# A change to a kernel

A Trainium2 kernel in raw Bass. Each change is traced through the code before it is run; then its result is given, and at the end why.

## The inputs

From the reference program:

~~~python
kernel_name = 'mk_gnn_resnorm_d2_gnn_r8_336cfc'
_drawn_inputs = setup_inputs
def setup_inputs(seed: int=0):
    np.random.seed(seed)
    _w = jnp.asarray
    def _rec_inputs():
        import jax
        import jax.numpy as jnp
        _gk = jax.random.key(seed)
        x = -0.000202 + 1 * jax.random.normal(jax.random.fold_in(_gk, 1), (12500, 64), jnp.float32)
        src = jax.random.randint(jax.random.fold_in(_gk, 2), (400000,), 0, 12500, jnp.int32)
        dst = jnp.minimum((12500 * jax.random.uniform(jax.random.fold_in(_gk, 3), (400000,)) ** 2.0).astype(jnp.int32), 99999)
        _o = jnp.argsort(dst, stable=True)
        src = src[_o]
        dst = dst[_o]
        edge_attr_64 = -2.25437e-05 + 0.999858 * jax.random.normal(jax.random.fold_in(_gk, 12), (400000, 64), jnp.float32)
        edge_type_32 = jax.random.randint(jax.random.fold_in(_gk, 13), (400000,), 0, 32, jnp.int32)
        return (x, src, dst, edge_attr_64, edge_type_32)
    x, src, dst, edge_attr_64, edge_type_32 = _rec_inputs()
    def _L0_gnn_setup():
        import jax, jax.numpy as jnp
        import numpy as np
        NEG_SLOPE = 0.01
        N, E, D, R = (12500, 125000, 64, 32)
        key = jax.random.key(seed)
        ks = jax.random.split(key, 8)
        return {'nfeat': jax.random.normal(ks[0], (N, D), dtype=jnp.float32), 'efeat': jax.random.normal(ks[1], (E, D), dtype=jnp.float32), 'src': jax.random.randint(ks[2], (E,), 0, N, dtype=jnp.int32), 'dst': jax.random.randint(ks[3], (E,), 0, N, dtype=jnp.int32), 'etype': jax.random.randint(ks[4], (E,), 0, R, dtype=jnp.int32), 'relation_weight': jax.random.normal(ks[5], (R, D, D), dtype=jnp.float32) * 0.05, 'res_w1': jax.random.normal(ks[6], (D, D), dtype=jnp.float32) * 0.05, 'res_w2': jax.random.normal(ks[7], (D, D), dtype=jnp.float32) * 0.05}
    _L0_gnn_all = _L0_gnn_setup()
    _L0_gnn_in = {k: v for k, v in _L0_gnn_all.items() if k in ('relation_weight', 'res_w1', 'res_w2')}
    del _L0_gnn_all
    def _L1_gnn_setup():
        import jax, jax.numpy as jnp
        import numpy as np
        key = jax.random.key(seed)
        k1, k2, k3 = jax.random.split(key, 3)
        N_SRC, N_DST, E, D = (12500, 12500, 200000, 64)
        h = jax.random.normal(k1, (N_SRC, D), dtype=jnp.float32)
        src_idx = jax.random.randint(k2, (E,), 0, N_SRC, dtype=jnp.int32)
        dst_idx = jax.random.randint(k3, (E,), 0, N_DST, dtype=jnp.int32)
        return {'h': h, 'src_idx': src_idx, 'dst_idx': dst_idx, 'num_src': N_SRC, 'num_dst': N_DST}
    _L1_gnn_all = _L1_gnn_setup()
    _L1_gnn_in = {k: v for k, v in _L1_gnn_all.items() if k in ()}
    del _L1_gnn_all
    return {'x': x, 'src': src, 'dst': dst, 'edge_attr_64': edge_attr_64, 'edge_type_32': edge_type_32, 'L0_gnn_relation_weight': _L0_gnn_in['relation_weight'], 'L0_gnn_res_w1': _L0_gnn_in['res_w1'], 'L0_gnn_res_w2': _L0_gnn_in['res_w2']}
def setup_inputs(seed=0):
    import zlib
    import numpy as np
    out = dict(_drawn_inputs(seed))
    spreads = {}
    factors = {}
    for name, (base, spread) in spreads.items():
        noise = np.random.default_rng([zlib.crc32(name.encode()), seed]).standard_normal(out[name].shape)
        drawn = base * np.exp(spread * noise) if base else spread * noise
        out[name] = jnp.asarray(drawn.astype(out[name].dtype))
    for name, factor in factors.items():
        out[name] = (out[name] * factor).astype(out[name].dtype)
    return out
~~~

## The kernel

This version passes the check below. Parts that the changes do not touch are left out, as marked.

~~~python
import concourse.bass as bass
from concourse import mybir
from contextlib import ExitStack
F32 = mybir.dt.float32
BF16 = mybir.dt.bfloat16
I32 = mybir.dt.int32
U8 = mybir.dt.uint8
ALU = mybir.AluOpType
ACT = mybir.ActivationFunctionType
AX = mybir.AxisListType
P = 128
N, E, D, R = 12500, 400000, 64, 32
T = E // P
G = 25
CHUNKS = T // G
PAIRS = CHUNKS // 2
NB = -(-N // P)
NPAD = NB * P
TAILROWS = N - (NB - 1) * P
GB = 7
GROUPS = NB // GB
PB = 2 * GB
W = D + 1
RW = D + 2
BIG = 1.0e30
EPS = 1.0e-5
SLOPE = 0.01
PAIR_ROWS = R // 2
VECS = 3
KEYS = 4 * R
MT = 5 * G
FAR = 55
TPP = (CHUNKS - FAR) // 5
TILES = P * TPP
WINDOWS = NPAD // 4
STEPS = TILES - 1 + N // 4
K = 15
PER = 6
BLOCKS = PER * FAR
UC = -(-(BLOCKS * K + 1) // P)
KSLOTS, WSLOTS = 4, 3
ALL_TILES = E // MT
# ... lines 43 to 49 stand in the diff
assert PLACES % 2 == 1 and ALL_TILES * MT == E and ALL_TILES % P == 0
assert KEYS == P and BLOCKS * K >= STEPS and FAR % 5 == 0 and FAR % 2 == 1 and PER % 2 == 0 and PER % WSLOTS == 0
def later(count):
    return not (isinstance(count, int) and count == 0)
def in_rows(v, rows, n):
    flat = v if len(v.shape) == 2 else v.rearrange("p w t -> p (w t)")
    return flat[:, 0:rows * (1 + n)].rearrange("p (w t) -> p w t", t=1 + n)
class Steps:
    def __init__(self, engine, sem):
        self.engine, self.sem, self.base, self.n = engine, sem, 0, 0
    def at(self, base):
        self.base, self.n = base, 0
    def then(self, instruction):
        self.n += 1
        instruction.then_inc(self.sem, 1)
        self.engine.wait_ge(self.sem, self.base + self.n)
def node_gathers(pool, pool_past, link_sem, idx, rows, rows_in, table):
    def gather(g, s):
        pool.wait_ge(link_sem, g + 1)
        pool.sem_inc(pool_past, 1)
        for b in range(GB):
            pool.indirect_dma_start(out=rows[:, s, b, :], out_offset=None, in_=table,
                                    in_offset=bass.IndirectOffsetOnAxis(ap=idx[:, s, b:b + 1], axis=0)).then_inc(rows_in[s], 16)
    with pool.Fori(0, GROUPS // 2) as i:
        gather(2 * i, 0)
        gather(2 * i + 1, 1)
def wide_of(v, n=D):
    return v.unsqueeze(2).to_broadcast([P, v.shape[1], n])
def attention_nodes(nc, sb, ps, sem, res_w1, res_w2, x, xs, ident, iota_row, pool_past, node_end, valid, key, tail,
                    count_s, sums0, yf):
    with ExitStack() as c:
        DEEP = 4
        landed = sb(c, "landed_n", [P, DEEP, GB, RW])
        rows = sb(c, "rows_n", [P, PB, RW])
        mask = sb(c, "mask_n", [P, GROUPS // 2, PB * P])
        shifted = sb(c, "shifted_n", [P, GROUPS // 2])
        carry = sb(c, "carry_n", [P, PB, RW])
        carry_max = sb(c, "carry_max", [P, PB])
        no_edge = sb(c, "no_edge", [P, NB])
        ex_in = sb(c, "ex_in_n", [P, 2, PB])
        most = sb(c, "most", [P, PB])
        both = sb(c, "both", [P, PB, 2, D])
        bothT = sb(c, "bothT", [P, 2, GB, P])
        part = sb(c, "part", [P, 2, PB, D])
        z = sb(c, "z", [P, PB, D])
        sq = sb(c, "sq", [P, PB, D])
        eps = sb(c, "eps", [P, 1])
        spare = sb(c, "spare", [P, 2])
        rstd = sb(c, "rstd", [P, PB])
        w_raw = sb(c, "w_raw", [D, 2, D])
        wT = sb(c, "wT", [P, D])
        BANK = 512
        ps_c = ps(c, "ps_c", [P, 2, BANK])
        ps_t = [ps(c, f"ps_t{k}", [P, 4, P]) for k in range(2)]
        ps_o = [ps(c, f"ps_o{k}", [P, 2, BANK]) for k in range(2)]
        ps_w = ps_c[:, 0, 0:D]
        ex = ps_t[1][:, 3, 0:2 * PB].rearrange("p (k b) -> p k b", k=2)
        den = ps_t[1][:, 3, 2 * PB:3 * PB]
        stat = ps_o[1][:, 1, GB * D:GB * D + 4 * PB].rearrange("p (k b) -> p k b", k=4)
        def by_group(v, n):
            return v.rearrange("p (s b) d -> p s b d", s=n)
        def wide_by_group(v, n, width):
            return v.rearrange("p (s b) -> p s b", s=n).unsqueeze(3).to_broadcast([P, n, GB, width])
        def in_banks(v, n, width):
            return v[:, 0:n, 0:GB * width].rearrange("p s (b d) -> p s b d", d=width)
        rows_in = [sem(c, f"rows_in{s}") for s in range(DEEP)]
        rows_ready = sem(c, "rows_ready_n")
        vstep, w_in = sem(c, "vstep_n"), sem(c, "w_in_n")
        mask_ready, carry_mm, carry_ready = sem(c, "mask_ready"), sem(c, "carry_mm"), sem(c, "carry_ready")
        ex_arg, ex_done, eps_ready = sem(c, "ex_arg_n"), sem(c, "ex_done_n"), sem(c, "eps_ready")
        both_ready, both_t, bothT_ready = sem(c, "both_ready"), sem(c, "both_t"), sem(c, "bothT_ready")
        prod, part_ready = sem(c, "prod"), sem(c, "part_ready")
        centred, sq_ready = sem(c, "centred"), sem(c, "sq_ready")
        var_ready, std_ready, y_ready = sem(c, "var_ready"), sem(c, "std_ready"), sem(c, "y_ready")
        w_mm, w_ready = sem(c, "w_mm"), sem(c, "w_ready")
        sqrt_set, exp_set = sem(c, "sqrt_set"), sem(c, "exp_set")
        rstd_ready, xs_done = sem(c, "rstd_ready"), sem(c, "xs_done")
        x_pad, x_in = sem(c, "x_pad_n"), sem(c, "x_in_n")
        pairs = GROUPS // 2
        turns = ((0, 1),) + tuple((g, 2) for g in range(1, GROUPS - 1, 2)) + ((GROUPS - 1, 1),)
# ... lines 130 to 133 left out
        with nc.Block() as block:
# ... lines 135 to 153 left out
            def _(dve):
# ... lines 155 to 191 left out
                def residual(i, g, n):
# ... lines 193 to 202 left out
                    link.then(nc.vector.tensor_reduce(stat[:, 0, 0:nb], z_n, AX.X, ALU.add))
                    link.then(nc.vector.tensor_scalar(stat[:, 0, 0:nb], stat[:, 0, 0:nb], 1.0 / D, None, ALU.mult))
                    nc.vector.tensor_tensor(z_n, z_n, wide_of(stat[:, 0, 0:nb]), ALU.subtract).then_inc(centred, 1)
                def variance(i, g, n):
                    nb = n * GB
                    dve.wait_ge(sq_ready, i + 1)
                    nc.vector.tensor_reduce(stat[:, 1, 0:nb], sq[:, 0:nb, :], AX.X, ALU.add).then_inc(var_ready, 1)
                def normed(i, g, n):
# ... lines 211 to 215 left out
                    nc.vector.tensor_tensor(yf[:, at, :], z[:, 0:nb, :], wide_of(stat[:, 1, 0:nb]), ALU.mult).then_inc(y_ready, 1)
# ... lines 217 to 343 left out
def mean_nodes(nc, sb, ps, sem, xs, iota_row, pool_past, node_end, valid, key, tail, count_d, sums1, out):
    with ExitStack() as c:
# ... lines 346 to 362 left out
        with nc.Block() as block:
# ... lines 364 to 376 left out
                sp.dma_start(out[(NB - 1) * P:N, :], y[0:TAILROWS, 1, GB - 1, :]).then_inc(y_out[1], 16)
                sp.wait_ge(y_out[0], 16 * (GROUPS // 2))
                sp.wait_ge(y_out[1], 16 * (GROUPS // 2 + 1))
            @block.gpsimd
            def _(pool):
                node_gathers(pool, pool_past, staged, idx, rows, rows_in, sums1)
            @block.vector
            def _(dve):
                link = Steps(dve, vstep)
                SETUP, PER_PAIR = 2, 2 * 8
                def stage(g, s):
                    nc.vector.tensor_copy(idx[:, s, :], node_end[:, bass.ds(g * GB, GB)]).then_inc(staged, 1)
                nc.vector.memset(eps[:, :], EPS).then_inc(eps_ready, 1)
                link.then(nc.vector.tensor_copy(shifted[:, :], key[:, :]))
                stage(0, 0)
                stage(1, 1)
                link.then(nc.vector.tensor_copy(ps_valid[:, :], valid[:, :]))
                def masks(g, s, i, last):
                    nc.vector.tensor_scalar(mask[:, s, :], iota_row[:, 0:GB * P], shifted[:, 0:1], None, ALU.is_equal).then_inc(mask_ready, 1)
                    dve.wait_ge(mask_ready, g + 1)
                    link.then(nc.vector.tensor_scalar(shifted[:, :], shifted[:, :], float(-GB * P), None, ALU.add))
                def residual(g, s, i, last):
                    at = bass.ds(g * GB, GB)
                    dve.wait_ge(rows_in[s], 16 * GB * (i + 1))
                    link.then(nc.vector.tensor_tensor(z[:, s, :, :], rows[:, s, :, :], wide_of(ps_valid[:, at]), ALU.mult))
                    if not last:
                        stage(g + 2, s)
                    dve.wait_ge(carry_mm, g + 1)
                    zp = ps_c[s][:, :, :]
                    link.then(nc.vector.tensor_tensor(zp, z[:, s, :, :], zp, ALU.add))
                    link.then(nc.vector.tensor_tensor(zp, zp, wide_of(count_d[:, at]), ALU.mult))
                    link.then(nc.vector.tensor_tensor(zp, zp, xs[:, at, :], ALU.add))
                    link.then(nc.vector.tensor_reduce(stat[:, s, 0, :], zp, AX.X, ALU.add))
                    link.then(nc.vector.tensor_scalar(stat[:, s, 0, :], stat[:, s, 0, :], 1.0 / D, None, ALU.mult))
                    nc.vector.tensor_tensor(zp, zp, wide_of(stat[:, s, 0, :]), ALU.subtract).then_inc(centred, 1)
                def variance(g, s, i, last):
                    dve.wait_ge(sq_ready, g + 1)
                    nc.vector.tensor_reduce(stat[:, s, 1, :], sq[:, s, :, :], AX.X, ALU.add).then_inc(var_ready, 1)
                def normed(g, s, i, last):
                    dve.wait_ge(std_ready, g + 1)
                    link.then(nc.vector.reciprocal(stat[:, s, 3, :], stat[:, s, 2, :]))
                    if later(i):
                        dve.wait_ge(y_out[s], 16 * i)
                    nc.vector.tensor_tensor(y[:, s, :, :], ps_c[s][:, :, :], wide_of(stat[:, s, 3, :]), ALU.mult).then_inc(y_ready, 1)
                def pair(i, last):
                    link.at(SETUP + PER_PAIR * i)
                    for step in (masks, residual, variance, normed):
                        step(2 * i, 0, i, last)
                        step(2 * i + 1, 1, i, last)
                    assert link.n == PER_PAIR, link.n
                pair(0, False)
                with dve.Fori(1, GROUPS // 2 - 1) as i:
                    pair(i, False)
                pair(GROUPS // 2 - 1, True)
            @block.scalar
            def _(act):
                act.wait_ge(eps_ready, 1)
                def squares(g, s):
                    act.wait_ge(centred, g + 1)
                    nc.scalar.activation(sq[:, s, :, :], ps_c[s][:, :, :], ACT.Square).then_inc(sq_ready, 1)
                def deviations(g, s):
                    act.wait_ge(var_ready, g + 1)
                    nc.scalar.activation(stat[:, s, 2, :], stat[:, s, 1, :], ACT.Sqrt, bias=eps[:, 0:1], scale=1.0 / D).then_inc(std_ready, 1)
                with act.Fori(0, GROUPS // 2) as i:
                    for step in (squares, deviations):
                        step(2 * i, 0)
                        step(2 * i + 1, 1)
            @block.tensor
            def _(pe):
                def carries(g, s):
                    pe.wait_ge(mask_ready, g + 1)
                    for b in range(GB):
                        last = nc.tensor.matmul(ps_c[s][:, b, :], mask[:, s, b * P:(b + 1) * P], tail[:, 0:D], start=True, stop=True)
                    last.then_inc(carry_mm, 1)
                with pe.Fori(0, GROUPS // 2) as i:
                    carries(2 * i, 0)
                    carries(2 * i + 1, 1)
def neighbour_sums(nc, sb, ps, sem, src, dst, yf, iota_row, ident, upto, ones, pool_past, head_place, key, tail,
                   tile_rows, place_list, sums1):
    with ExitStack() as c:
# ... lines 457 to 463 stand in the diff
        high_key = sb(c, "high_key", [P, 2, MT], BF16)
        keys = sb(c, "keys_t", [P, 2, 2, P], BF16)
        now = sb(c, "now", [P, PLACES], I32)
        was = sb(c, "was", [P, PLACES], I32)
        nxt = sb(c, "nxt", [P, PLACES], I32)
        place_no = sb(c, "place_no", [P, PLACES])
        node_of = sb(c, "node_of", [P, PLACES])
        same = sb(c, "same_p", [P, PLACES])
        sum_t = sb(c, "sum_t", [P, 2, D])
        run = sb(c, "run_p", [P, 2, D])
        small = sb(c, "small_p", [P, 2])
        low_i = sb(c, "low_i", [P, ALL_TILES // P], I32)
        high_i = sb(c, "high_i", [P, ALL_TILES // P], I32)
        marks = sb(c, "marks_p", [P, PLACES])
        all_p = sb(c, "all_p", [P, PLACES])
        cum = sb(c, "cum_p", [P, PLACES])
        cum_rows = sb(c, "cum_rows", [P, P], I32)
        zeros = sb(c, "zeros_p", [1, 16], I32)
        TILE_OF = ALL_TILES // P
        HALF_ROW = (MT + 1) // 2
        flat = columns[:, 1, :, :].rearrange("p u h -> p (u h)")
        whole = columns[:, 0, :, :].rearrange("p u h -> p (u h)")
        src_i = whole[:, 0:2 * TILE_OF * MT].bitcast(I32)
# ... lines 487 to 493 stand in the diff
        ps_s = [ps(c, f"ps_s{k}", [P, BANK]) for k in range(2)]
        ps_k = [ps(c, f"ps_k{k}", [P, BANK]) for k in range(2)]
        ps_m = ps_u[0][:, 0, 0:3 * P].rearrange("p (k j) -> p k j", k=3)
        ps_list = ps_u[0][0:PLACES, 0, 3 * P:4 * P]
        src_in, list_out, list_in = sem(c, "src_in"), sem(c, "list_out"), sem(c, "list_in")
        table_out, table_dst = sem(c, "table_out"), sem(c, "table_dst")
        iota_ready, zero_ready, hots_ready = sem(c, "iota_ready_p"), sem(c, "zero_ready"), sem(c, "hots_ready_p")
        packed_ready, plan_mm, marks_ready = sem(c, "packed_ready"), sem(c, "plan_mm"), sem(c, "marks_ready_p")
        cum_ready, vstep, place_ready = sem(c, "cum_ready_p"), sem(c, "vstep_p"), sem(c, "place_ready")
        part_ready, rest_ready = sem(c, "part_ready_p"), sem(c, "rest_ready")
        row_in = [sem(c, f"row_in{s}") for s in range(2)]
        key_ready, key_mm, keys_ready = sem(c, "key_ready"), sem(c, "key_mm"), sem(c, "keys_ready_p")
        hot_ready, unit_mm, unit_taken = sem(c, "hot_ready"), sem(c, "unit_mm"), sem(c, "unit_taken")
        sum_mm, run_ready, run_out = sem(c, "sum_mm"), sem(c, "run_ready_p"), sem(c, "run_out")
        pe_past = sem(c, "pe_past_p")
        tile_view = tile_rows.rearrange("(p k) w -> p k w", k=TILE_OF)
        sums_v = sums1.rearrange("(p j) d -> p j d", p=P)
        with nc.Block() as block:
            @block.sync
            def _(sp):
                sp.dma_start(src_i, src.rearrange("(p t) -> p t", p=P)).then_inc(src_in, 16)
                sp.dma_start(tile_rows[:, 2 * HALF_ROW:ROW].bitcast(I32), dst.rearrange("(t e) -> t e", e=MT)).then_inc(table_dst, 16)
                sp.wait_ge(zero_ready, 1)
                sp.dma_start(place_list[0:16].unsqueeze(0), zeros[:, :]).then_inc(list_out, 16)
                sp.dma_start(place_list[16 + P * PLACES:].unsqueeze(0), zeros[:, :]).then_inc(list_out, 16)
                sp.wait_ge(packed_ready, 1)
                sp.dma_start(tile_view[:, :, 0:2 * HALF_ROW], packed[:, :, :, :].rearrange("p k a e -> p k (a e)").bitcast(F32)).then_inc(table_out, 16)
                sp.wait_ge(cum_ready, 2)
                sp.dma_start(place_list[16:16 + P * PLACES].rearrange("(c p) -> c p", p=P), cum_rows[0:PLACES, :]).then_inc(list_out, 16)
                sp.wait_ge(list_out, 48)
                for to, at in ((now, 16), (was, 15), (nxt, 17)):
                    sp.dma_start(to[:, :], place_list[at:at + P * PLACES].rearrange("(p j) -> p j", p=P)).then_inc(list_in, 16)
                sp.wait_ge(run_ready, 1)
                sp.dma_start(sums_v[:, 0:1, :], run[:, 1:2, :]).then_inc(run_out, 16)
                for j in range(1, PLACES, 2):
                    sp.wait_ge(run_ready, j + 2)
                    sp.dma_start(sums_v[:, j:j + 2, :], run[:, :, :]).then_inc(run_out, 16)
                sp.wait_ge(run_out, 16 * (1 + PLACES // 2))
            @block.gpsimd
            def _(pool):
                pool.iota(place_no[:, :], [[1, PLACES]], base=0, channel_multiplier=PLACES,
                          allow_small_or_imprecise_dtypes=True).then_inc(iota_ready, 1)
                pool.wait_ge(list_in, 48)
                pool.sem_inc(pool_past, 1)
                pool.wait_ge(table_out, 16)
                pool.sem_inc(pool_past, 1)
                pool.wait_ge(table_dst, 16)
                pool.sem_inc(pool_past, 1)
                for j in range(PLACES):
                    if j >= 2:
                        pool.wait_ge(key_mm, j - 1)
                        pool.sem_inc(pool_past, 1)
                    pool.indirect_dma_start(out=rows[:, j % 2, :], out_offset=None, in_=tile_rows,
                                            in_offset=bass.IndirectOffsetOnAxis(ap=now[:, j:j + 1], axis=0)).then_inc(row_in[j % 2], 16)
            @block.vector
            def _(dve):
                link = Steps(dve, vstep)
                nc.vector.memset(zeros[:, :], 0).then_inc(zero_ready, 1)
                nc.vector.tensor_copy(iota_two[:, :, :], iota_row[:, 0:P].unsqueeze(2).to_broadcast([P, P, 2]))
                nc.vector.tensor_copy(ident_b[:, :], ident[:, :])
                nc.vector.tensor_scalar(low_i[:, :], head_place[:, :], P - 1, None, ALU.bitwise_and)
                link.then(nc.vector.tensor_scalar(high_i[:, :], head_place[:, :], 7, None, ALU.logical_shift_right))
                nc.vector.tensor_tensor(place_l, iota_row[:, 0:P].unsqueeze(1).to_broadcast([P, TILE_OF, P]),
                                        low_i[:, :].unsqueeze(2).to_broadcast([P, TILE_OF, P]), ALU.is_equal)
                nc.vector.tensor_tensor(place_h, iota_row[:, 0:PLACES].unsqueeze(1).to_broadcast([P, TILE_OF, PLACES]),
                                        high_i[:, :].unsqueeze(2).to_broadcast([P, TILE_OF, PLACES]), ALU.is_equal).then_inc(hots_ready, 1)
                dve.wait_ge(src_in, 16)
                by_tile = src_i.rearrange("p (k e) -> p k e", e=MT)
                digits = digit.rearrange("p (k e) -> p k e", e=MT)
                link.then(nc.vector.tensor_scalar(digits, by_tile, LOW - 1, None, ALU.bitwise_and))
                dve.wait_ge(plan_mm, 1)
                nc.vector.tensor_copy(marks[:, :], ps_m[:, 0, 0:PLACES]).then_inc(marks_ready, 1)
                link.then(nc.vector.tensor_copy(packed[:, :, 0, 0:MT], digits))
                dve.wait_ge(plan_mm, 2)
                link.then(nc.vector.tensor_copy(all_p[:, :], ps_m[:, 2, 0:PLACES]))
                link.then(nc.vector.tensor_tensor_scan(cum[:, :], ones[:, 0:PLACES], all_p[:, :], 0.0, ALU.mult, ALU.add))
                link.then(nc.vector.tensor_tensor(cum[:, :], cum[:, :], all_p[:, :], ALU.subtract))
                nc.vector.tensor_tensor(cum[:, :], cum[:, :], ps_m[:, 1, 0:PLACES], ALU.add).then_inc(cum_ready, 1)
                link.then(nc.vector.tensor_scalar(digits, by_tile, 7, None, ALU.logical_shift_right))
                dve.wait_ge(plan_mm, 3)
                nc.vector.tensor_copy(cum_rows[0:PLACES, :], ps_list).then_inc(cum_ready, 1)
                nc.vector.memset(packed[:, :, :, MT:], 0.0)
                nc.vector.tensor_scalar(packed[:, :, 1, 0:MT], digits, 1.0, None, ALU.add).then_inc(packed_ready, 1)
                dve.wait_ge(part_ready, 1)
                nc.vector.tensor_tensor(yf[:, :, :], yf[:, :, :], parts[:, :, 0, :], ALU.subtract).then_inc(rest_ready, 1)
                dve.wait_ge(list_in, 48)
                dve.wait_ge(iota_ready, 1)
                nc.vector.tensor_tensor(same[:, :], now[:, :], was[:, :], ALU.subtract)
                link.then(nc.vector.tensor_tensor(node_of[:, :], place_no[:, :], now[:, :], ALU.subtract))
                nc.vector.tensor_tensor(small[:, 0:1], nxt[:, PLACES - 1:PLACES], now[:, PLACES - 1:PLACES], ALU.subtract)
                link.then(nc.vector.tensor_scalar(small[:, 1:2], node_of[:, PLACES - 1:PLACES], 5.0, None, ALU.add))
                link.then(nc.vector.tensor_tensor(small[:, 1:2], small[:, 1:2], small[:, 0:1], ALU.mult))
                nc.vector.tensor_scalar(key[:, :], small[:, 1:2], -5.0, None, ALU.add)
                link.then(nc.vector.memset(run[:, 0, :], 0.0))
                def high_keys(j):
                    s = j % 2
                    row = rows[:, s, :]
                    dve.wait_ge(row_in[s], 16 * (j // 2 + 1))
                    nc.vector.scalar_tensor_tensor(out=high_key[:, s, :], in0=row[:, 2 * HALF_ROW:ROW].bitcast(I32), scalar=node_of[:, j:j + 1],
                                                   in1=row[:, HALF_ROW:2 * HALF_ROW].bitcast(BF16)[:, 0:MT], op0=ALU.is_equal,
                                                   op1=ALU.mult).then_inc(key_ready, 1)
                def hots(j, q):
                    n, s, b = QUARTS * j + q, j % 2, q % 2
                    if q == 0:
                        dve.wait_ge(keys_ready, j + 1)
                    if n >= 2:
                        dve.wait_ge(unit_mm, UNITS // QUARTS * (n - 1))
                    for v, (to, first, wide) in enumerate(((hot_l, 0, LOW), (hot_h, 1, NB))):
                        of = keys[0:MT, s, v, q * QU:(q + 1) * QU].rearrange("e (u w) -> e u w", w=2)
                        hot = nc.vector.tensor_tensor(to[0:MT, b, :, :, :],
                                                      iota_two[0:MT, first:first + wide, :].unsqueeze(1).to_broadcast([MT, QU // 2, wide, 2]),
                                                      of.unsqueeze(2).to_broadcast([MT, QU // 2, wide, 2]), ALU.is_equal)
                    hot.then_inc(hot_ready, 1)
# ... lines 607 to 615 stand in the diff
                        dve.wait_ge(run_out, 16 * (j // 2 + 1))
                    nc.vector.scalar_tensor_tensor(out=run[:, slot, :], in0=run[:, 1 - slot, :], scalar=same[:, j:j + 1],
                                                   in1=sum_t[:, 1, :], op0=ALU.mult, op1=ALU.add).then_inc(run_ready, 1)
                high_keys(0)
                dve.wait_ge(part_ready, 2)
                nc.vector.tensor_tensor(parts[:, :, 2, :], yf[:, :, :], parts[:, :, 1, :], ALU.subtract).then_inc(rest_ready, 1)
                for j in range(PLACES):
                    if j + 1 < PLACES:
                        high_keys(j + 1)
                    for q in range(QUARTS):
                        hots(j, q)
                    if j >= 2:
                        combine(j - 2)
                combine(PLACES - 2)
                combine(PLACES - 1)
                dve.wait_ge(run_ready, PLACES)
                nc.vector.tensor_copy(tail[:, 0:D], run[:, 1, :])
            @block.scalar
            def _(act):
                nc.scalar.copy(parts[:, :, 0, :], yf[:, :, :]).then_inc(part_ready, 1)
                act.wait_ge(rest_ready, 1)
                nc.scalar.copy(parts[:, :, 1, :], yf[:, :, :]).then_inc(part_ready, 1)
                def take_keys(j):
                    act.wait_ge(key_mm, j + 1)
                    nc.scalar.copy(keys[0:MT, j % 2, :, :], ps_k[j % 2][0:MT, 0:2 * P].rearrange("e (v u) -> e v u", v=2)).then_inc(keys_ready, 1)
                take_keys(0)
                for j in range(PLACES):
                    if j + 1 < PLACES:
                        take_keys(j + 1)
                    for i in range(UNITS):
                        n = UNITS * j + i
                        if j >= 2 and i == 0:
                            act.wait_ge(sum_mm, j - 1)
                        if j == 0 and i == 0:
                            act.wait_ge(table_out, 16)
                        act.wait_ge(unit_mm, n + 1)
                        nc.scalar.copy(columns[:, j % 2, i * UU:(i + 1) * UU, :].rearrange("p (b u) h -> p b (u h)", b=UB),
                                       ps_u[n % 2][:, :, 0:UU // UB * NB]).then_inc(unit_taken, 1)
            @block.tensor
            def _(pe):
                pe.wait_ge(hots_ready, 1)
                for k in range(TILE_OF):
                    last = nc.tensor.matmul(ps_m[:, 0, 0:PLACES], place_l[:, k, :], place_h[:, k, :], start=k == 0, stop=k == TILE_OF - 1)
                last.then_inc(plan_mm, 1)
                pe.wait_ge(marks_ready, 1)
                nc.tensor.matmul(ps_m[:, 1, 0:PLACES], upto[:, :], marks[:, :], start=True, stop=True)
                nc.tensor.matmul(ps_m[:, 2, 0:PLACES], ones[:, :], marks[:, :], start=True, stop=True).then_inc(plan_mm, 1)
                pe.wait_ge(cum_ready, 1)
                nc.tensor.matmul(ps_list, cum[:, :], ident[:, :], start=True, stop=True).then_inc(plan_mm, 1)
                def turn_keys(j, s):
                    pe.wait_ge(key_ready, j + 1)
                    if not isinstance(j, int) or j >= 2:
                        pe.wait_ge(keys_ready, j - 1)
                    nc.tensor.matmul(ps_k[s][0:MT, 0:P], rows[:, s, 0:HALF_ROW].bitcast(BF16)[:, 0:MT], ident_b[:, :], start=True, stop=True)
                    nc.tensor.matmul(ps_k[s][0:MT, P:2 * P], high_key[:, s, :], ident_b[:, :], start=True, stop=True).then_inc(key_mm, 1)
                def unit(j, i):
                    if not isinstance(j, int) or UNITS * j + i >= 2:
                        pe.wait_ge(unit_taken, UNITS * j + i - 1)
                    if i % (UNITS // QUARTS) == 0:
                        pe.wait_ge(hot_ready, QUARTS * j + i // (UNITS // QUARTS) + 1)
                    b = i // (UNITS // QUARTS) % 2
                    for t in range(UU):
                        u = (i * UU + t) % QU
                        last = nc.tensor.matmul(ps_u[i % 2][:, t // (UU // UB), t % (UU // UB) * NB:(t % (UU // UB) + 1) * NB],
                                                hot_l[0:MT, b, u // 2, :, u % 2], hot_h[0:MT, b, u // 2, :, u % 2], start=True, stop=True)
                    last.then_inc(unit_mm, 1)
                def sums(j, s, h0, h1):
                    if h0 == 0 and (not isinstance(j, int) or j >= 2):
                        pe.wait_ge(run_ready, j - 1)
                    for h in range(h0, h1):
                        last = nc.tensor.matmul(ps_s[s][:, 0:3 * D], columns[:, s, :, h], parts[:, h, :, :].rearrange("p a d -> p (a d)"),
                                                start=h == 0, stop=h == NB - 1)
                    if h1 == NB:
                        last.then_inc(sum_mm, 1)
                def share(i):
                    return 0 if i < 1 else -(-NB * i // (UNITS - 1))
                def group(j, s, first=False, final=False):
                    if not final:
                        turn_keys(j + 1, 1 - s)
                    for i in range(UNITS):
                        unit(j, i)
                        if i and not first:
                            sums(j - 1, 1 - s, share(i - 1), share(i))
                pe.wait_ge(cum_ready, 2)
                turn_keys(0, 0)
                group(0, 0, first=True)
                pe.wait_ge(rest_ready, 2)
                pe.sem_inc(pe_past, 1)
                group(1, 1)
# ... lines 705 to 710 left out
                pe.wait_ge(unit_taken, UNITS * PLACES)
                sums(PLACES - 1, 0, 0, NB)
def gnn_program(nc, x, src, dst, edge_attr, etype, rel_w, res_w1, res_w2, out):
    ctx = ExitStack()
    with ctx:
        def sb(c, name, shape, dt=F32):
            return c.enter_context(nc.sbuf_tensor(name, shape, dt))
# ... lines 718 to 782 left out
        with ExitStack() as c1:
# ... lines 784 to 814 left out
            TILE_OF = T // MT
# ... lines 816 to 843 left out
            first_low = sb(c1, "first_low", [P, TILE_OF], I32)
            first_high = sb(c1, "first_high", [P, TILE_OF], I32)
            node_low = kk[:, :, :].rearrange("p u e -> p (u e)")[:, 0:TILE_OF * P // 2].bitcast(BF16).rearrange("p (k j) -> p k j", j=P)
            node_high = kk[:, :, :].rearrange("p u e -> p (u e)")[:, TILE_OF * P // 2:TILE_OF * (P + NB) // 2].bitcast(BF16).rearrange("p (k j) -> p k j", j=NB)
# ... lines 848 to 862 left out
            tile_at = sb(c1, "tile_at", [P, TILE_OF], I32)
# ... lines 864 to 887 left out
            with nc.Block() as block:
# ... lines 889 to 946 left out
                def _(pool):
# ... lines 948 to 970 left out
                    pool.iota(tile_at[:, :], [[1, TILE_OF]], base=0, channel_multiplier=TILE_OF,
# ... lines 972 to 1011 left out
                def _(pe):
# ... lines 1013 to 1034 left out
                    for k in range(TILE_OF):
                        last = nc.tensor.matmul(ps_n[:, 0, :], node_low[:, k, :], node_high[:, k, :], start=k == 0, stop=k == TILE_OF - 1)
# ... lines 1037 to 1061 left out
                def _(dve):
# ... lines 1063 to 1088 left out
                    nc.vector.tensor_tensor(node_low[:, :, :], iota_row[:, 0:P].unsqueeze(1).to_broadcast([P, TILE_OF, P]),
                                            first_low[:, :].unsqueeze(2).to_broadcast([P, TILE_OF, P]), ALU.is_equal)
                    part(dve, quarters, 3, 4)
                    nc.vector.tensor_tensor(node_high[:, :, :], iota_row[:, 0:NB].unsqueeze(1).to_broadcast([P, TILE_OF, NB]),
                                            first_high[:, :].unsqueeze(2).to_broadcast([P, TILE_OF, NB]), ALU.is_equal).then_inc(hots_ready, 1)
# ... lines 1094 to 1137 left out
                    def search(q):
# ... lines 1139 to 1142 left out
                        nc.vector.tensor_reduce(in_tile[:, at], upto_node[:, :, :], AX.X, ALU.add).then_inc(searched, 1)
# ... lines 1144 to 1203 left out
        with ExitStack() as c2:
# ... lines 1205 to 1214 left out
            BANK = 512
# ... lines 1216 to 1224 left out
            add = sb(c2, "add", [P, W, 1 + G])
# ... lines 1226 to 1231 left out
            after = sb(c2, "after", [P, P])
# ... lines 1233 to 1272 left out
            with nc.Block() as block:
# ... lines 1274 to 1365 left out
                def _(dve):
# ... lines 1367 to 1409 left out
                    def back(c, s, i, link, far=False, t0=0, t1=G, before=G):
# ... lines 1411 to 1441 left out
                        nc.vector.tensor_reduce(att_t, prod[:, t0:t1, :], AX.X, ALU.add).then_inc(att_done, 1)
# ... lines 1443 to 1498 left out
                    def tails():
# ... lines 1500 to 1507 left out
                        plan.then(nc.vector.tensor_reduce(small[:, 2:3], work[:, :], AX.X, ALU.max))
                        nc.vector.tensor_tensor(small[:, 3:4], tail[:, W:RW], small[:, 2:3], ALU.subtract).then_inc(ex_arg, 1)
                        plan.then(nc.vector.tensor_tensor(work[:, :], group[:, :], after[:, :], ALU.mult))
                        plan.then(nc.vector.tensor_reduce(small[:, 0:1], work[:, :], AX.X, ALU.max))
# ... lines 1512 to 1652 left out
        yf = sb(ctx, "yf", [P, NB, D])
        attention_nodes(nc, sb, ps, sem, res_w1, res_w2, x, xs, ident, iota_row, pool_past, node_end, valid, key, tail,
                        count_s, sums0, yf)
        neighbour_sums(nc, sb, ps, sem, src, dst, yf, iota_row, ident, upto, ones, pool_past, head_place, key, tail,
# ... lines 1657 to 1677 left out
~~~

## The check

Each version is built for the chip and then run in the instruction-level simulator with its race detector on. The run must end, and the outputs must be finite and agree with the reference within bounds. A version can fail by a data race, a semaphore race, a deadlock, NaN or inf, wrong values, a read of memory that it has not written, or a refusal by the build. The simulator fills memory that was never written with NaN and refuses most reads of bytes that still belong to an earlier tile. The race detector takes semaphore waits and drains, with what follows from them, as order. Queue order serves between TensorE's matmuls and transposes, except in the row-tile case below; on another engine it does not order a compute instruction's write after an earlier compute instruction's read, whatever the distance. It also counts as data races, when nothing orders them, two engines on one PSUM bank and 32-partition quadrant, reads included; two matmuls from different row tiles of one tiling mode into one bank and quadrant; and two Pool instructions in which different Q7 cores both read or both write the same 16 partitions, the cores being counted from each operand's start partition. A wait on an engine's compute instruction covers its earlier compute instructions. Most reads of SBUF or PSUM bytes last written under another tensor's name are refused, padding included.

## Change 1, to the kernel above

~~~diff
--- before.py
+++ after.py
@@ -43,7 +43,7 @@
 PLACES = -(-(ALL_TILES - 1 + N) // P)
 LOW = P
 ROW = 2 * ((MT + 1) // 2) + MT
-QUARTS, UNITS = 4, 16
+QUARTS, UNITS = 2, 16
 QU, UU = P // QUARTS, P // UNITS
 MADE = "made by the program itself, in these bounds"
 assert T * P == E and NB * P >= N and G * CHUNKS == T and GB * GROUPS == NB and GROUPS % 2 == 0
@@ -457,7 +457,7 @@
         parts = sb(c, "parts", [P, NB, 3, D], BF16)
         columns = sb(c, "columns", [P, 2, P, NB], BF16)
         hot_l = sb(c, "hot_l", [P, 2, QU // 2, LOW, 2], BF16)
-        hot_h = sb(c, "hot_h", [P, 2, QU // 2, NB, 2], BF16)
+        hot_h = yf[:, :, :].rearrange("p b d -> p (b d)").bitcast(BF16).rearrange("p (k u h w) -> p k u h w", k=2, u=QU // 2, h=NB)
         iota_two = sb(c, "iota_two", [P, P, 2], BF16)
         ident_b = sb(c, "ident_b", [P, P], BF16)
         rows = sb(c, "tile_row", [P, 2, ROW])
@@ -487,7 +487,7 @@
         digit = whole[:, 2 * TILE_OF * MT:4 * TILE_OF * MT].bitcast(I32) if 4 * TILE_OF * MT <= P * NB else None
         packed = flat[:, 0:2 * TILE_OF * 2 * HALF_ROW].rearrange("p (k a e) -> p k a e", a=2, e=2 * HALF_ROW)
         place_l = hot_l[:, 0, :, :, :].rearrange("p u c w -> p (u c w)")[:, 0:TILE_OF * P].rearrange("p (k j) -> p k j", j=P)
-        place_h = hot_h[:, 0, :, :, :].rearrange("p u c w -> p (u c w)")[:, 0:TILE_OF * PLACES].rearrange("p (k j) -> p k j", j=PLACES)
+        place_h = hot_l[:, 1, :, :, :].rearrange("p u c w -> p (u c w)")[:, 0:TILE_OF * PLACES].rearrange("p (k j) -> p k j", j=PLACES)
         BANK = 512
         UB = 2
         ps_u = [ps(c, f"ps_u{k}", [P, UB, BANK]) for k in range(2)]
@@ -607,9 +607,7 @@
                 def combine(j):
                     s, slot = j % 2, (j + 1) % 2
                     dve.wait_ge(sum_mm, j + 1)
-                    link.then(nc.vector.tensor_copy(sum_t[:, 0, :], ps_s[s][:, 2 * D:3 * D]))
-                    link.then(nc.vector.tensor_tensor(sum_t[:, 0, :], sum_t[:, 0, :], ps_s[s][:, D:2 * D], ALU.add))
-                    link.then(nc.vector.tensor_tensor(sum_t[:, 1, :], sum_t[:, 0, :], ps_s[s][:, 0:D], ALU.add))
+                    link.then(nc.vector.tensor_reduce(sum_t[:, 1, :], ps_s[s][:, 0:3 * D].rearrange("p (a d) -> p d a", a=3), AX.X, ALU.add))
                     if j:
                         dve.wait_ge(run_ready, j)
                     if j and slot == 0:
~~~

### Trace

1. The hunks, in order.
- `QUARTS` goes 4 to 2, so `QU` goes 32 to 64; `UU` stays 8.
- `hot_h` loses its own buffer and becomes a BF16 view of `yf`.
- `place_h` moves from `hot_h` to `hot_l[:, 1]`.
- `combine` replaces two adds and a copy by one `tensor_reduce` from `ps_s[s]` into `sum_t[:, 1, :]`, so two `link` waits go.

2. Shapes. MT=125, ALL_TILES=3200, PLACES=123, NB=98, TILE_OF=25. `yf` is 98*64=6272 fp32, or 12544 BF16; `hot_h` needs 2*32*98*2=12544, an exact fit. `hot_l` grows from 16384 to 32768 bytes and the old `hot_h` gave back 12544, a net 3840 bytes per partition. The other allocations are partly left out, so no total can be formed.

3. Plan tables. `place_l` takes 25*128=3200 elements and `place_h` 25*123=3075, each inside a half of 32*128*2=8192. PE reads them before `plan_mm` 1, which DVE waits on long before `hots`. This move closes.

4. Quarter counts. Unit i uses `b = i // 8 % 2` and `u = (i*8+t) % 64`; units 0 to 7 read b=0 and wait `hot_ready` 2j+1, units 8 to 15 read b=1 and wait 2j+2. `hots` n=2 waits `unit_mm` 8, which is all of quarter 0; n=3 waits 16. At the last j=122, n=245 waits 8*244=1952, produced by units already fed. No cycle appears, and PE reads of a half are finished before it is rewritten.

5. Is `yf` dead when `hot_h` is first written? ACT's readers are the two copies; the second increments `part_ready` to 2, which DVE waits on. The last reader is DVE itself: `nc.vector.tensor_tensor(parts[:, :, 2, :], yf[:, :, :], parts[:, :, 1, :], ALU.subtract).then_inc(rest_ready, 1)`. It reads all of `yf`.

6. Next on DVE come `high_keys(1)`, then `hots(0, 0)`, whose v=1 instruction writes `hot_h` b=0, the first half of `yf`. What waits lie between?
- `row_in[1]` at 16 comes from Pool's gather j=1, which waits on nothing after the tables.
- `keys_ready` 1 comes from `take_keys(0)`, from `key_mm` 1, from `key_ready` 1, which `high_keys(0)` raised before the subtract was issued.
- n=0, so there is no `unit_mm` wait.
- `rest_ready` 2 is waited on by PE, and only after `group(0, 0, first=True)`, which itself needs `hot_ready` 1.

So no wait covers the subtract. Queue order on DVE does not order a write after an earlier read under the stated check; the Trainium skill's VectorE page likewise warns that the drain is no data-visibility fence for consecutive operations. The write and the read overlap unordered. The b=1 write in `hots(0, 1)` has n=1 and also no covering wait.

7. The new reduce itself: `ps_s[s][:, 0:3 * D]` viewed as p d a has strides 1 and 64 elements within one bank, and `AX.X` sums three fp32 terms into 64 SBUF values. It has one PSUM input, within the Trainium skill's PSUM rule for VectorE. `sum_mm` j+1 covers the producing matmuls. The sum order differs by fp32 rounding only.

8. The removed waits. `combine(j-1)` ends with a read of `sum_t[:, 1, :]` that raises `run_ready` to j. Formerly the first `link.then` wait of `combine(j)`, on the copy into slot 0, covered that read before slot 1 was written. Now the reduce writes slot 1 first, and `dve.wait_ge(run_ready, j)` stands after it. Does anything earlier cover it?
- `sum_mm` j+1 needs `run_ready` j-1, which reaches only `combine(j-2)`.
- In iteration j+2, `hots` wait on units fed by `hots(j+1, ...)`, issued before `combine(j-1)`.
- `keys_ready` j+3 goes back to `high_keys(j+2)`, also earlier.

At the end, `combine(122)` follows `combine(121)` with `sum_mm` 123 alone, whose `sums` waited on `run_ready` 121, one short of 122. This is a second unordered write after a read.

9. Weighing. Shapes, operands, counts and the plan tables hold. Two write-after-read pairs on DVE lack any semaphore order, on every schedule. The `yf` overlap is met first, at the first `hots`; the `sum_t` one follows from `combine(1)` on. The forecast is that the race detector reports a data race.

Verdict before the run: it fails with a data race (chance of passing: 5 in 100).

### Result

The version failed with a data race.

~~~text
RaceCondition: Single-core race (core 0)
WRITE(yf) without proper synchronization with prior op READ(yf) which is DVE instruction #4498, but this WRITE is only synchronized with DVE instructions through #4497.
Prior Instruction I-12918 : DVE TensorTensor wait:S[part_ready_p]>=2 out=[dt.bfloat16@parts_set+128:[[18816, 128], [192, 98], [1, 64]]] in=[dt.float32@yf_set:[[6272, 128], [1, 6272]], dt.bfloat16@parts_set+64:[[18816, 128], [192, 98], [1, 64]]] op=AluOpType.subtract  update:S[rest_ready]++1
Current Instruction I-12923 : DVE TensorTensor out=[dt.bfloat16@yf_set:[[12544, 125], [1, 6272]]] in=[dt.bfloat16@iota_two_set+2:[[256, 125], [0, 32], [1, 196]], dt.bfloat16@keys_t_set+128:[[512, 125], [2, 32], [0, 98], [1, 2]]] op=AluOpType.is_equal  update:S[hot_ready]++1
~~~

## Trying a fix

Step 6 found it: DVE instruction #4498, the `parts[:, :, 2, :]` subtract, reads `yf` unwaited, so I-12923, the `hot_h` write, is ordered only through #4497. DVE must wait for `rest_ready` 2. Step 8's `sum_t` overlap needs the `run_ready` wait ahead of the reduce.

~~~diff
--- before.py
+++ after.py
@@ -608,7 +608,7 @@
                     s, slot = j % 2, (j + 1) % 2
                     dve.wait_ge(sum_mm, j + 1)
-                    link.then(nc.vector.tensor_reduce(sum_t[:, 1, :], ps_s[s][:, 0:3 * D].rearrange("p (a d) -> p d a", a=3), AX.X, ALU.add))
                     if j:
                         dve.wait_ge(run_ready, j)
+                    link.then(nc.vector.tensor_reduce(sum_t[:, 1, :], ps_s[s][:, 0:3 * D].rearrange("p (a d) -> p d a", a=3), AX.X, ALU.add))
                     if j and slot == 0:
                         dve.wait_ge(run_out, 16 * (j // 2 + 1))
@@ -618,4 +618,5 @@
                 dve.wait_ge(part_ready, 2)
                 nc.vector.tensor_tensor(parts[:, :, 2, :], yf[:, :, :], parts[:, :, 1, :], ALU.subtract).then_inc(rest_ready, 1)
+                dve.wait_ge(rest_ready, 2)
                 for j in range(PLACES):
                     if j + 1 < PLACES:
~~~

The `rest_ready` wait completes the last read of `yf` before either half of `hot_h` is written; both increments come from earlier DVE instructions, so no cycle arises. The moved wait completes the read of `sum_t[:, 1, :]` before the reduce, with counts unchanged. No space is added. The main risk is a left-out reader of `yf` or a later fault that the race hid; the printed slot counts for `hot_l`, `hot_h` and `keys` hold, so passing is likely. Chance of passing: 89 in 100.

The patched version passed the check.

The run confirms that both waits together satisfy the check; neither was tested alone, and the patched version was not run on a chip. The patch cures both overlaps by ordering each write after the read, and keeps the view of `yf`, the larger quarters and the single reduce. It makes `high_keys(1)` wait for the subtract, and each reduce from `combine(1)` on wait for the preceding `run` update.

## Why change 1 failed

The rule comes from the check as stated: off TensorE, queue order does not order a compute instruction's write after an earlier compute instruction's read. In the starting kernel `hot_h` had its own buffer, and the `link` wait on the first copy in `combine` covered the earlier read of `sum_t`.

Whether a chip would be harmed is not settled: the stale reads that the Trainium skill's VectorE page reports are of a read after a write, and here the write follows the read.

The trace in hindsight. The forecast of the trace was right. Step 6 decided it, by tracing `keys_ready` 1 back to before the subtract.

The first run got past the build, which settles step 2's open question of space: the buffers fit, though the total cannot be formed from the printed lines.

Step 8's second overlap was not reported, since the run stopped at `yf`. That it would be flagged is likely, but no run shows it: the patched version mends both at once.

To carry over. When a scratch buffer is replaced by a view of a tensor thought dead, find that tensor's last use on each engine and a semaphore wait or drain that orders the first new write after it, even where both stand on one queue other than TensorE's. When chained steps are fused, check which earlier reads and writes their removed waits covered.
